# Layer norm, linear attention and a sign-weight feed-forward gate with residual

A Trainium2 kernel in raw Bass for eight cores, and a series of changes to it. Each change is traced through the code, then its result is given.

Each core owns 2,048 rows of one batch entry and first scans all 4,096 rows in 32 subtiles: VectorE and ScalarE normalise, TensorE transposes and projects keys and values, and `ps_kv` and `ps_ks` accumulate the attention sums. Two chunks of 1,024 rows then run 16 query units, the output projection, 64 up units and 64 down units, and a gate that forms silu of the down result, times the attention output, plus `x`. Query, up and down weights pass through the six slots of `wring`; ScalarE computes the signs in the first chunk and the sync queue stores them to `sgnS`, from which the second chunk reloads them. The five 32 KiB blocks of `big` and the eight PSUM banks are reused from phase to phase. Every ordering between engines and transfers is an explicit semaphore count.

## The inputs

The reference program's inputs, by name, type and shape, before any split over the cores:

~~~text
L0_attn_hidden_states: float32 [4, 4096, 2048]
L0_attn_Wq: float32 [2048, 2048]
L0_attn_bq: float32 [2048]
L0_attn_Wk: float32 [512, 2048]
L0_attn_bk: float32 [512]
L0_attn_Wv: float32 [512, 2048]
L0_attn_bv: float32 [512]
L0_attn_Wo: float32 [2048, 2048]
L0_ffn_up_weight: float32 [8192, 2048]
L0_ffn_down_weight: float32 [2048, 8192]
L0_ffn_up_scale: float32 [8192]
L0_ffn_down_scale: float32 [2048]
L0_ffn_output_scale: float32 [1]
~~~

## The kernel

This version passes the check below.

~~~python
import numpy as np
from contextlib import ExitStack
import concourse.bass as bass
import concourse.mybir as mybir
from concourse.bass_utils import run_bass_kernel_spmd
F32 = mybir.dt.float32
BF16 = mybir.dt.bfloat16
AF = mybir.ActivationFunctionType
ALU = mybir.AluOpType
B, S, DM, H, KVH, DH = 4, 4096, 2048, 16, 4, 8192
KD = KVH * 128
DC = DM // 128
HC = DH // 128
G = H // KVH
T = S // 2
CT = 1024
NCH = T // CT
NSUB = S // 128
NOWN = T // 128
NG = DM // 512
TB = CT // 512
TT = CT // 128
NW = 6
NR = 4
UNITS = H + HC + HC
U0 = H
D0 = H + HC
NP = DM // 512
JQ = HC // 4
KB32 = 32768
def is_signed(u):
    return U0 <= u < UNITS
def is_query(u):
    return u % UNITS < U0
def query_loads(u):
    return sum(1 for v in range(u % NW, u + 1, NW) if is_query(v))
def sign_loads(u):
    return sum(1 for v in range(u % NW, u + 1, NW) if not is_query(v) and not is_signed(v))
def sign_stores(u):
    return sum(1 for v in range(u % NW, u + 1, NW) if is_signed(v))
def build():
    nc = bass.Bass("TRN2", target_bir_lowering=False)
    def ext(name, shape, kind="ExternalInput", dt=F32):
        return nc.dram_tensor(name, shape, dt, kind=kind)
    x_own = ext("x_own", [T, DM])
    x_oth = ext("x_oth", [T, DM])
    wq_pre = ext("wq_pre", [H, 128, DM])
    wo_pre = ext("wo_pre", [NP, 128, H * 512])
    up_pre = ext("up_pre", [HC, 128, DM])
    dn_pre = ext("dn_pre", [HC, 128, DM])
    wk_cm = ext("wk_cm", [128, DC * KD])
    wv_cm = ext("wv_cm", [128, DC * KD])
    bq_d = ext("bq_t", [128, H])
    bk_d = ext("bk_r", [1, KD])
    bv_d = ext("bv_r", [1, KD])
    us_d = ext("us_t", [128, HC])
    ds_d = ext("ds_r", [1, DM])
    os_d = ext("os_r", [1, 1])
    y_d = ext("y", [T, DM], "ExternalOutput")
    sgnS = ext("sgnS", [2 * HC, 128, DM], "Internal", BF16)
    xnS = ext("xnS", [128, DC * CT], "Internal", BF16)
    sS = ext("sS", [T // 128, NP, 128, 512], "Internal", BF16)
    with ExitStack() as top:
        def sem(name):
            return top.enter_context(nc.semaphore(name))
        def sb(name, shape, dt):
            return top.enter_context(nc.sbuf_tensor(name, shape, dt))
        ident = sb("ident", [128, 128], BF16)
        kvb = sb("kvb", [128, KD], BF16)
        ksbc = sb("ksbc", [128, KVH * 128], BF16)
        ksf = sb("ksf", [128, KVH], F32)
        ones_b = sb("ones_b", [128, 128], BF16)
        ceps5 = sb("ceps5", [128, 1], F32)
        ceps6 = sb("ceps6", [128, 1], F32)
        bq_t = sb("bq_tb", [128, H], F32)
        usc = sb("uscb", [128, HC], F32)
        os_bc = sb("os_bc", [128, 1], F32)
        bn24 = [sb(f"bn24_{i}", [128, 6 * NG], F32) for i in range(4)]
        mv = [sb(f"mv{i}", [128, 2], F32) for i in range(4)]
        lnv = [sb(f"lnv{i}", [128, 1], F32) for i in range(4)]
        rstd = [sb(f"rstd{i}", [128, 1], F32) for i in range(4)]
        negmr = [sb(f"negmr{i}", [128, 1], F32) for i in range(4)]
        wring = [sb(f"wring{i}", [128, DM], BF16) for i in range(NW)]
        raw_slab = sb("raw_slab", [128, NR * DM], BF16)
        big = sb("big", [128, 5 * KB32 // 2], BF16)
        def part(slab, byte0, nbytes, dt):
            piece = slab[:, byte0 // 2:(byte0 + nbytes) // 2]
            return piece if dt == BF16 else piece.bitcast(dt)
        def blk(k, byte0, nbytes, dt):
            return part(big, k * KB32 + byte0, nbytes, dt)
        raw = [part(raw_slab, i * 4096, 4096, BF16) for i in range(NR)]
        kb = [part(raw_slab, i * 2048, 2048, F32) for i in range(2)]
        ke = [part(raw_slab, 4096 + i * 2048, 2048, F32) for i in range(2)]
        sk_t = [part(raw_slab, 8192 + i * 1024, 1024, BF16) for i in range(2)]
        v_t = [part(raw_slab, 10240 + i * 1024, 1024, BF16) for i in range(2)]
        bk_bc = part(raw_slab, 12288, 2048, F32)
        bv_bc = part(raw_slab, 14336, 2048, F32)
        x_t = [blk(0, i * 8192, 8192, F32) for i in range(4)]
        xn_tm = [blk(1, i * 4096, 4096, BF16) for i in range(4)]
        xo = [blk(1, 16384 + i * 4096, 4096, BF16) for i in range(4)]
        wkb = blk(2, 0, 16384, BF16)
        wvb = blk(2, 16384, 16384, BF16)
        xn_first = blk(4, 0, KB32, BF16)
        xn_second_tmp = blk(3, 0, KB32, BF16)
        xn_second = blk(0, 0, KB32, BF16)
        xnT = [xn_first, xn_second]
        attn_t = blk(2, 0, KB32, BF16)
        wo_sl = [blk(3, i * 16384, 16384, BF16) for i in range(2)]
        e_q = [blk(1, i * 2048, 2048, F32) for i in range(4)]
        r_q = [blk(1, 8192 + i * 2048, 2048, F32) for i in range(4)]
        sq_t = [blk(1, 16384 + i * 1024, 1024, BF16) for i in range(4)]
        lnn = [blk(1, 20480 + i * 2048, 2048, F32) for i in range(2)]
        rec = [blk(1, 24576 + i * 2048, 2048, F32) for i in range(2)]
        s_st = [blk(1, 28672 + i * 1024, 1024, BF16) for i in range(4)]
        HBLK = [[0, 1, 2, 3], [4, 1, 2, 3]]
        def hid(c, j):
            return blk(HBLK[c][j // 16], (j % 16) * 2048, 2048, BF16)
        EBLK = [4, 0]
        dsb = [[blk(EBLK[c], i * 2048, 2048, F32) for i in range(2)] for c in range(2)]
        tb = [[blk(EBLK[c], 4096 + i * 2048, 2048, F32) for i in range(8)] for c in range(2)]
        s_ld = [[blk(EBLK[c], 20480 + i * 1024, 1024, BF16) for i in range(4)] for c in range(2)]
        x_ld = [[blk(EBLK[c], 24576 + i * 2048, 2048, F32) for i in range(4)] for c in range(2)]
        with ExitStack() as pa:
            ps_tr = [pa.enter_context(nc.psum_tensor(f"ps_tr{i}", [128, DM], BF16))
                     for i in range(2)]
            ps_k = pa.enter_context(nc.psum_tensor("ps_k", [128, 512], F32))
            ps_v = pa.enter_context(nc.psum_tensor("ps_v", [128, 512], F32))
            ps_kv = pa.enter_context(nc.psum_tensor("ps_kv", [128, KD], F32))
            ps_ks = pa.enter_context(nc.psum_tensor("ps_ks", [128, KVH], F32))
        PS = [top.enter_context(nc.psum_tensor(f"psc{i}", [128, 512], F32)) for i in range(8)]
        RING = [PS[0:4], PS[4:8]]
        AUX = [PS[4:8], PS[0:4]]
        smalls_in = sem("smalls_in")
        ident_s = sem("ident_s")
        ones_s = sem("ones_s")
        wk_in = [sem(f"wk_in{i}") for i in range(4)]
        wv_in = [sem(f"wv_in{i}") for i in range(4)]
        x_in = [sem(f"x_in{i}") for i in range(4)]
        stats = sem("stats")
        aggr = sem("aggr")
        lnv_s = sem("lnv_s")
        rstd_s = sem("rstd_s")
        negmr_s = sem("negmr_s")
        xn_s = sem("xn_s")
        tr_s = sem("tr_s")
        fm_s = sem("fm_s")
        kps_s = sem("kps_s")
        vps_s = sem("vps_s")
        kb_s = sem("kb_s")
        kneg_s = sem("kneg_s")
        ke_s = sem("ke_s")
        sk_s = sem("sk_s")
        vt_s = sem("vt_s")
        kv_s = sem("kv_s")
        ksf_s = sem("ksf_s")
        kvb_s = sem("kvb_s")
        xn_out = sem("xn_out")
        xn_back = sem("xn_back")
        w_in = [sem(f"w_in{i}") for i in range(NW)]
        sg_in = [sem(f"sg_in{i}") for i in range(NW)]
        w_out = [sem(f"w_out{i}") for i in range(NW)]
        raw_in = [sem(f"raw_in{i}") for i in range(NR)]
        sgn_s = sem("sgn_s")
        unit_s = sem("unit_s")
        eq_s = sem("eq_s")
        rq_s = sem("rq_s")
        sq_s = sem("sq_s")
        nps_s = sem("nps_s")
        pm_s = sem("pm_s")
        lnn_s = sem("lnn_s")
        rec_s = sem("rec_s")
        attn_s = sem("attn_s")
        wo_in = [sem(f"wo_in{i}") for i in range(2)]
        wops_s = sem("wops_s")
        wev_s = sem("wev_s")
        s_out = [sem(f"s_out{i}") for i in range(4)]
        relu_s = sem("relu_s")
        dna_s = sem("dna_s")
        dsb_in = [sem(f"dsb_in{i}") for i in range(2)]
        s_in = [sem(f"s_in{i}") for i in range(4)]
        xr_in = [sem(f"xr_in{i}") for i in range(4)]
        tmul_s = sem("tmul_s")
        silu_s = sem("silu_s")
        gs_s = sem("gs_s")
        yadd_s = sem("yadd_s")
        y_out = [sem(f"y_out{i}") for i in range(8)]
        def xn_dst(st):
            if st < TT:
                return xn_first.rearrange("p (d t) -> p d t", d=DC)[:, :, st * 128:(st + 1) * 128]
            if st < NOWN:
                k = st - TT
                return xn_second_tmp.rearrange(
                    "p (d t) -> p d t", d=DC)[:, :, k * 128:(k + 1) * 128]
            return xo[st % 4].rearrange("p (d t) -> p d t", d=DC)
        def slot_free(e, u):
            if u >= NW:
                e.wait_ge(unit_s, u - NW + 1)
                if is_signed(u - NW):
                    e.wait_ge(w_out[u % NW], 16 * sign_stores(u - NW))
        def tensor_program(e):
            def transposes(st):
                e.wait_ge(xn_s, st + 1)
                if st == 0:
                    e.wait_ge(ident_s, 2)
                if st >= 2:
                    e.wait_ge(fm_s, st - 1)
                for dc in range(DC):
                    mm = e.transpose(ps_tr[st % 2][:, dc * 128:(dc + 1) * 128],
                                     xn_tm[st % 4][:, dc * 128:(dc + 1) * 128], ident[:])
                mm.then_inc(tr_s, 1)
            def kv_sum(st):
                p = st % 2
                e.wait_ge(sk_s, st + 1)
                e.wait_ge(vt_s, st + 1)
                if st == 0:
                    e.wait_ge(ones_s, 3)
                for kh in range(KVH):
                    first = st == 0 and kh == 0
                    final = st == NSUB - 1 and kh == KVH - 1
                    cols = slice(kh * 128, (kh + 1) * 128)
                    e.matmul(ps_kv[:, cols], sk_t[p][:, cols], v_t[p][:, cols],
                             start=first, stop=final, skip_group_check=True)
                    mm = e.matmul(ps_ks[:, kh:kh + 1], sk_t[p][:, cols], ones_b[:, 0:1],
                                  start=first, stop=final, skip_group_check=True)
                mm.then_inc(kv_s, 1)
            transposes(0)
            for st in range(NSUB):
                if st + 1 < NSUB:
                    transposes(st + 1)
                xd = xn_dst(st)
                e.wait_ge(fm_s, st + 1)
                if st >= 1:
                    e.wait_ge(kb_s, st)
                for dc in range(DC):
                    if st == 0 and dc % 4 == 0:
                        e.wait_ge(wk_in[dc // 4], 16)
                    mm = e.matmul(ps_k[:, :], xd[:, dc, :], wkb[:, dc * KD:(dc + 1) * KD],
                                  start=(dc == 0), stop=(dc == DC - 1))
                mm.then_inc(kps_s, 1)
                if st >= 1:
                    e.wait_ge(vt_s, st)
                for dc in range(DC):
                    if st == 0 and dc % 4 == 0:
                        e.wait_ge(wv_in[dc // 4], 16)
                    mm = e.matmul(ps_v[:, :], xd[:, dc, :], wvb[:, dc * KD:(dc + 1) * KD],
                                  start=(dc == 0), stop=(dc == DC - 1))
                mm.then_inc(vps_s, 1)
                if st >= 1:
                    kv_sum(st - 1)
            def weights_ready(c, u):
                g = c * UNITS + u
                if is_signed(g):
                    e.wait_ge(sgn_s, u - U0 + 1)
                elif is_query(g):
                    e.wait_ge(w_in[g % NW], 16 * query_loads(g))
                else:
                    e.wait_ge(sg_in[g % NW], 16 * sign_loads(g))
            def ring_unit(c, u):
                g = c * UNITS + u
                weights_ready(c, u)
                if u == 0 and c == 1:
                    e.wait_ge(xn_back, 16)
                if u < 2:
                    if c == 0:
                        e.wait_ge(fm_s, NSUB)
                    else:
                        e.wait_ge(tmul_s, 28)
                elif u - 2 < H:
                    e.wait_ge(rq_s, 2 * (c * H + u - 1))
                    e.wait_ge(eq_s, 2 * (c * H + u - 1))
                else:
                    e.wait_ge(relu_s, 2 * (c * HC + u - 1 - U0))
                for dc in range(DC):
                    for b in range(TB):
                        mm = e.matmul(RING[c][(u % 2) * 2 + b][:, :],
                                      wring[g % NW][:, dc * 128:(dc + 1) * 128],
                                      xnT[c][:, dc * CT + b * 512:dc * CT + (b + 1) * 512],
                                      start=(dc == 0), stop=(dc == DC - 1))
                mm.then_inc(unit_s, 1)
            def attn_tail(c, f):
                n = c * H + f
                kh = f // G
                cols = slice(kh * 128, (kh + 1) * 128)
                if f == 0 and c == 0:
                    e.wait_ge(kvb_s, 5)
                    e.wait_ge(kb_s, NSUB)
                    e.wait_ge(vt_s, NSUB)
                elif f == 0:
                    e.wait_ge(tmul_s, 32)
                for b in range(TB):
                    e.wait_ge(sq_s, 2 * n + b + 1)
                    if f >= 1:
                        e.wait_ge(lnn_s, 2 * (n - 1) + b + 1)
                    e.matmul(AUX[c][2 + b][:, :], ksbc[:, cols], sq_t[(f % 2) * 2 + b],
                             start=True, stop=True).then_inc(nps_s, 1)
                for b in range(TB):
                    if f >= 1:
                        e.wait_ge(attn_s, 2 * (n - 1) + b + 1)
                    e.matmul(AUX[c][b][:, :], kvb[:, cols], sq_t[(f % 2) * 2 + b],
                             start=True, stop=True).then_inc(pm_s, 1)
            def down_half(c, q, half):
                g = c * UNITS + D0 + q
                p, jq = q // JQ, q % JQ
                banks = AUX[c] if half == 0 else RING[c]
                if half == 0:
                    weights_ready(c, D0 + q)
                if p == 0:
                    e.wait_ge(relu_s, 2 * (c * HC + 4 * jq + 4))
                if jq == 0:
                    if p >= 1:
                        e.wait_ge(tmul_s, c * 32 + (p - 1) * 8 + half * 4 + 4)
                    elif half == 0:
                        e.wait_ge(wev_s, 32 * (c + 1))
                    else:
                        e.wait_ge(relu_s, 2 * HC * (c + 1))
                for jj in range(4):
                    j = jq * 4 + jj
                    h = hid(c, j)
                    for t in range(4):
                        col = (half * 4 + t) * 128
                        mm = e.matmul(banks[t][:, :], h[:, col:col + 128],
                                      wring[g % NW][:, jj * 512:(jj + 1) * 512],
                                      start=(j == 0), stop=(j == HC - 1))
                if half == 1:
                    mm.then_inc(unit_s, 1)
                elif jq == JQ - 1:
                    mm.then_inc(dna_s, 1)
            for c in range(NCH):
                for f in range(H):
                    ring_unit(c, f)
                    if c == 0 and f == 0:
                        kv_sum(NSUB - 1)
                    if f >= 1:
                        attn_tail(c, f - 1)
                ring_unit(c, U0)
                attn_tail(c, H - 1)
                ring_unit(c, U0 + 1)
                for nb in range(NP):
                    e.wait_ge(wo_in[nb % 2], 16 * (c * 2 + nb // 2 + 1))
                    for t in range(TT):
                        m = nb * TT + t
                        if m == 0:
                            e.wait_ge(attn_s, 2 * H * (c + 1))
                            e.wait_ge(lnn_s, 2 * H * (c + 1))
                        elif m >= 4:
                            e.wait_ge(wev_s, c * 32 + m - 3)
                        for h in range(H):
                            mm = e.matmul(AUX[c][m % 4][:, :],
                                          attn_t[:, h * CT + t * 128:h * CT + (t + 1) * 128],
                                          wo_sl[nb % 2][:, h * 512:(h + 1) * 512],
                                          start=(h == 0), stop=(h == H - 1))
                        mm.then_inc(wops_s, 1)
                for u in range(U0 + 2, D0):
                    ring_unit(c, u)
                for q in range(HC):
                    down_half(c, q, 0)
                    if q >= 1:
                        down_half(c, q - 1, 1)
                down_half(c, HC - 1, 1)
        def vector_program(e):
            def ln_stats(st):
                sl = st % 4
                e.wait_ge(x_in[sl], 16 * (st // 4 + 1))
                if st >= 4:
                    e.wait_ge(negmr_s, st - 3)
                    e.wait_ge(lnv_s, st - 3)
                for g in range(NG):
                    e.bn_stats(bn24[sl][:, g * 6:(g + 1) * 6],
                               x_t[sl][:, g * 512:(g + 1) * 512]).then_inc(stats, 1)
                e.wait_ge(stats, NG * (st + 1))
                e.bn_aggr(mv[sl][:], bn24[sl][:]).then_inc(aggr, 1)
            def ln_shift(st):
                sl = st % 4
                e.wait_ge(rstd_s, st + 1)
                if st >= 4:
                    e.wait_ge(xn_s, st - 3)
                e.scalar_tensor_tensor(negmr[sl][:], mv[sl][:, 0:1], -1.0, rstd[sl][:],
                                       ALU.mult, ALU.mult).then_inc(negmr_s, 1)
            def to_features(st):
                e.wait_ge(tr_s, st + 1)
                if st >= NOWN + 4:
                    e.wait_ge(vps_s, st - 3)
                e.tensor_copy(xn_dst(st), ps_tr[st % 2][:, :].rearrange(
                    "p (d t) -> p d t", d=DC)).then_inc(fm_s, 1)
            e.memset(ones_b[:], 1.0).then_inc(ones_s, 1)
            e.memset(ceps5[:], 1e-5).then_inc(ones_s, 1)
            e.memset(ceps6[:], 1e-6).then_inc(ones_s, 1)
            for st in range(3):
                ln_stats(st)
                ln_shift(st)
            to_features(0)
            for st in range(NSUB):
                p = st % 2
                if st + 1 < NSUB:
                    to_features(st + 1)
                if st + 3 < NSUB:
                    ln_stats(st + 3)
                e.wait_ge(kps_s, st + 1)
                if st == 0:
                    e.wait_ge(smalls_in, 16 * 5)
                if st >= 2:
                    e.wait_ge(sk_s, st - 1)
                e.tensor_tensor(kb[p], ps_k[:, :], bk_bc, ALU.add).then_inc(kb_s, 1)
                e.wait_ge(kb_s, st + 1)
                e.tensor_scalar_min(ke[p], kb[p], 0.0).then_inc(kneg_s, 1)
                if st + 3 < NSUB:
                    ln_shift(st + 3)
                e.wait_ge(ke_s, st + 1)
                if st >= 2:
                    e.wait_ge(kv_s, st - 1)
                e.scalar_tensor_tensor(sk_t[p], kb[p], 0.0, ke[p],
                                       ALU.max, ALU.add).then_inc(sk_s, 1)
                e.wait_ge(vps_s, st + 1)
                e.tensor_tensor(v_t[p], ps_v[:, :], bv_bc, ALU.add).then_inc(vt_s, 1)
            def q_act(c, f):
                n = c * H + f
                e.wait_ge(unit_s, c * UNITS + f + 1)
                for b in range(TB):
                    i = (f % 2) * 2 + b
                    if f >= 2:
                        e.wait_ge(sq_s, 2 * (n - 2) + b + 1)
                    if b == 1:
                        e.wait_ge(eq_s, 2 * n + 1)
                    e.tensor_scalar(r_q[i], RING[c][i][:, :], bq_t[:, f:f + 1], 0.0,
                                    ALU.add, ALU.max).then_inc(rq_s, 1)
                for b in range(TB):
                    i = (f % 2) * 2 + b
                    e.wait_ge(eq_s, 2 * n + 2 - b)
                    e.wait_ge(rq_s, 2 * n + b + 1)
                    if f >= 2:
                        e.wait_ge(pm_s, 2 * (n - 2) + b + 1)
                    e.scalar_tensor_tensor(sq_t[i], e_q[i], 1.0, r_q[i],
                                           ALU.min, ALU.add).then_inc(sq_s, 1)
            def attn_scale(c, f):
                n = c * H + f
                for b in range(TB):
                    e.wait_ge(rec_s, 2 * n + b + 1)
                    e.wait_ge(pm_s, 2 * n + b + 1)
                    e.tensor_tensor(attn_t[:, f * CT + b * 512:f * CT + (b + 1) * 512],
                                    AUX[c][b][:, :], rec[b], ALU.mult).then_inc(attn_s, 1)
            def relu(c, u):
                j = u - U0
                e.wait_ge(unit_s, c * UNITS + u + 1)
                if c == 1 and j == 0:
                    for k in range(8):
                        e.wait_ge(y_out[k], 16 * NP)
                if j == 16:
                    for k in range(4):
                        e.wait_ge(s_out[k], 16 * 8 * (c + 1))
                for b in range(TB):
                    e.tensor_scalar(hid(c, j)[:, b * 512:(b + 1) * 512],
                                    RING[c][(u % 2) * 2 + b][:, :], usc[:, j:j + 1], 0.0,
                                    ALU.mult, ALU.max).then_inc(relu_s, 1)
            def gate(c, p, half):
                grp = (c * NP + p) * 2 + half
                banks = AUX[c] if half == 0 else RING[c]
                if half == 0:
                    e.wait_ge(dna_s, c * NP + p + 1)
                    e.wait_ge(dsb_in[p % 2], 16 * (c * 2 + p // 2 + 1))
                else:
                    e.wait_ge(unit_s, c * UNITS + D0 + (p + 1) * JQ)
                for t in range(4):
                    k = half * 4 + t
                    if c * NP + p >= 1:
                        e.wait_ge(y_out[k], 16 * (c * NP + p))
                    e.tensor_tensor(tb[c][k], banks[t][:, :], dsb[c][p % 2],
                                    ALU.mult).then_inc(tmul_s, 1)
                for t in range(4):
                    k = half * 4 + t
                    e.wait_ge(silu_s, grp * 4 + t + 1)
                    e.wait_ge(s_in[t], 16 * (grp + 1))
                    e.tensor_tensor(tb[c][k], tb[c][k], s_ld[c][t],
                                    ALU.mult).then_inc(gs_s, 1)
                for t in range(4):
                    k = half * 4 + t
                    e.wait_ge(gs_s, grp * 4 + t + 1)
                    e.wait_ge(xr_in[t], 16 * (grp + 1))
                    e.tensor_tensor(tb[c][k], tb[c][k], x_ld[c][t],
                                    ALU.add).then_inc(yadd_s, 1)
            for c in range(NCH):
                for f in range(H):
                    q_act(c, f)
                    if c == 0 and f == 0:
                        e.wait_ge(kv_s, NSUB)
                        e.tensor_copy(kvb[:], ps_kv[:, :]).then_inc(kvb_s, 1)
                        e.tensor_copy(ksf[:], ps_ks[:, :]).then_inc(ksf_s, 1)
                        e.wait_ge(ksf_s, 1)
                        for kh in range(KVH):
                            e.tensor_scalar(ksbc[:, kh * 128:(kh + 1) * 128], ones_b[:],
                                            ksf[:, kh:kh + 1], None,
                                            ALU.mult).then_inc(kvb_s, 1)
                    if f >= 1:
                        attn_scale(c, f - 1)
                relu(c, U0)
                attn_scale(c, H - 1)
                for u in range(U0 + 1, D0):
                    relu(c, u)
                for p in range(NP):
                    gate(c, p, 0)
                    gate(c, p, 1)
        def scalar_program(e):
            def ln_rstd(st):
                sl = st % 4
                e.wait_ge(aggr, st + 1)
                if st >= 4:
                    e.wait_ge(negmr_s, st - 3)
                e.activation(lnv[sl][:], mv[sl][:, 1:2], AF.Ln, bias=ceps5[:]).then_inc(lnv_s, 1)
                e.wait_ge(lnv_s, st + 1)
                e.activation(rstd[sl][:], lnv[sl][:], AF.Exp, scale=-0.5).then_inc(rstd_s, 1)
            def ln_apply(st):
                sl = st % 4
                e.wait_ge(negmr_s, st + 1)
                if st >= 4:
                    e.wait_ge(tr_s, st - 3)
                e.activation(xn_tm[sl], x_t[sl], AF.Identity,
                             scale=rstd[sl][:], bias=negmr[sl][:]).then_inc(xn_s, 1)
            e.dma_start(bq_t[:], bq_d[:, :]).then_inc(smalls_in, 16)
            e.dma_start(usc[:], us_d[:, :]).then_inc(smalls_in, 16)
            e.dma_start(os_bc[:], os_d[0:1, :].broadcast_to([128, 1])).then_inc(smalls_in, 16)
            e.dma_start(bk_bc, bk_d[0:1, :].broadcast_to([128, KD])).then_inc(smalls_in, 16)
            e.dma_start(bv_bc, bv_d[0:1, :].broadcast_to([128, KD])).then_inc(smalls_in, 16)
            e.wait_ge(ones_s, 3)
            for st in range(3):
                ln_rstd(st)
                ln_apply(st)
            for st in range(NSUB):
                if st + 3 < NSUB:
                    ln_rstd(st + 3)
                e.wait_ge(kneg_s, st + 1)
                e.activation(ke[st % 2], ke[st % 2], AF.Exp).then_inc(ke_s, 1)
                if st + 3 < NSUB:
                    ln_apply(st + 3)
            def q_exp(c, f):
                n = c * H + f
                e.wait_ge(unit_s, c * UNITS + f + 1)
                if c == 0 and f == 0:
                    e.wait_ge(smalls_in, 16 * 5)
                for b in (1, 0):
                    i = (f % 2) * 2 + b
                    if f >= 2:
                        e.wait_ge(sq_s, 2 * (n - 2) + b + 1)
                    if b == 0:
                        e.wait_ge(rq_s, 2 * n + 1)
                    e.activation(e_q[i], RING[c][i][:, :], AF.Exp,
                                 bias=bq_t[:, f:f + 1]).then_inc(eq_s, 1)
            def recip(c, f):
                n = c * H + f
                for b in range(TB):
                    e.wait_ge(nps_s, 2 * n + b + 1)
                    if n >= 1:
                        e.wait_ge(rec_s, 2 * (n - 1) + b + 1)
                    e.activation(lnn[b], AUX[c][2 + b][:, :], AF.Ln,
                                 bias=ceps6[:]).then_inc(lnn_s, 1)
                for b in range(TB):
                    e.wait_ge(lnn_s, 2 * n + b + 1)
                    if n >= 1:
                        e.wait_ge(attn_s, 2 * (n - 1) + b + 1)
                    e.activation(rec[b], lnn[b], AF.Exp, scale=-1.0).then_inc(rec_s, 1)
            def sign(u):
                r = u - U0
                e.wait_ge(raw_in[r % NR], 16 * (r // NR + 1))
                slot_free(e, u)
                e.sign(wring[u % NW][:], raw[r % NR]).then_inc(sgn_s, 1)
            def silu(c, p, half):
                grp = (c * NP + p) * 2 + half
                for t in range(4):
                    k = half * 4 + t
                    e.wait_ge(tmul_s, grp * 4 + t + 1)
                    e.activation(tb[c][k], tb[c][k], AF.Silu, scale=os_bc[:]).then_inc(silu_s, 1)
            for c in range(NCH):
                for f in range(H):
                    q_exp(c, f)
                    if f >= 1:
                        recip(c, f - 1)
                    if c == 0 and f + NW >= U0:
                        sign(f + NW)
                recip(c, H - 1)
                if c == 0:
                    sign(U0 + NW)
                    sign(U0 + 1 + NW)
                for m in range(NP * TT):
                    i = c * 32 + m
                    e.wait_ge(wops_s, i + 1)
                    if i >= 4:
                        e.wait_ge(s_out[m % 4], 16 * (i // 4))
                    e.copy(s_st[m % 4], AUX[c][m % 4][:, :]).then_inc(wev_s, 1)
                if c == 0:
                    for u in range(U0 + 2 + NW, D0 + NW):
                        sign(u)
                for q in range(HC):
                    if q % JQ == JQ - 2:
                        silu(c, q // JQ, 0)
                    if c == 0 and q + NW < HC:
                        sign(D0 + q + NW)
                    if q % JQ == JQ - 1:
                        silu(c, q // JQ, 1)
        def gpsimd_program(e):
            def w_load(c, f):
                g = c * UNITS + f
                slot_free(e, g)
                e.dma_start(wring[g % NW][:], wq_pre[f, :, :]).then_inc(w_in[g % NW], 16)
            def wo_load(c, nb):
                if nb >= 2:
                    e.wait_ge(wops_s, c * 32 + (nb - 1) * TT)
                elif c == 0:
                    e.wait_ge(xn_out, 16)
                    e.wait_ge(vps_s, NOWN)
                else:
                    e.wait_ge(unit_s, UNITS)
                e.dma_start(wo_sl[nb % 2], wo_pre[nb, :, :]).then_inc(wo_in[nb % 2], 16)
            def raw_load(r):
                if r >= NR:
                    e.wait_ge(sgn_s, r - NR + 1)
                else:
                    e.wait_ge(kv_s, NSUB)
                src = up_pre[r, :, :] if r < HC else dn_pre[r - HC, :, :]
                e.dma_start(raw[r % NR], src).then_inc(raw_in[r % NR], 16)
            for i in range(4):
                cols = slice(i * 4 * KD, (i + 1) * 4 * KD)
                e.dma_start(wkb[:, cols], wk_cm[:, cols]).then_inc(wk_in[i], 16)
            e.memset(ident[:], 0.0).then_inc(ident_s, 1)
            e.wait_ge(ident_s, 1)
            e.affine_select(out=ident[:], in_=ident[:], compare_op=ALU.not_equal,
                            fill=1.0, base=0, pattern=[[-1, 128]],
                            channel_multiplier=1).then_inc(ident_s, 1)
            for i in range(4):
                cols = slice(i * 4 * KD, (i + 1) * 4 * KD)
                e.dma_start(wvb[:, cols], wv_cm[:, cols]).then_inc(wv_in[i], 16)
            for f in range(NW):
                w_load(0, f)
            wo_load(0, 0)
            wo_load(0, 1)
            for r in range(NR):
                raw_load(r)
            for f in range(NW, H):
                w_load(0, f)
            for r in range(NR, NR + 8):
                raw_load(r)
            wo_load(0, 2)
            wo_load(0, 3)
            for r in range(NR + 8, 2 * HC):
                raw_load(r)
            for f in range(NW):
                w_load(1, f)
            wo_load(1, 0)
            wo_load(1, 1)
            for f in range(NW, H):
                w_load(1, f)
            wo_load(1, 2)
            wo_load(1, 3)
        def sync_program(e):
            def x_load(st):
                sl = st % 4
                src = x_own if st < NOWN else x_oth
                r0 = (st % NOWN) * 128
                if st >= 4:
                    e.wait_ge(xn_s, st - 3)
                    e.wait_ge(aggr, st - 3)
                e.dma_start(x_t[sl], src[r0:r0 + 128, :]).then_inc(x_in[sl], 16)
            def sign_store(u):
                e.wait_ge(sgn_s, u - U0 + 1)
                e.dma_start(sgnS[u - U0, :, :], wring[u % NW][:]).then_inc(w_out[u % NW], 16)
            def sign_load(u):
                g = UNITS + u
                slot_free(e, g)
                e.wait_ge(w_out[u % NW], 16 * sign_stores(u))
                e.dma_start(wring[g % NW][:], sgnS[u - U0, :, :]).then_inc(sg_in[g % NW], 16)
            def unit_step(c, u):
                if c == 0:
                    sign_store(u)
                else:
                    sign_load(u)
            def s_store(c, m):
                nb, t = m // TT, m % TT
                e.wait_ge(wev_s, c * 32 + m + 1)
                e.dma_start(sS[c * TT + t, nb, :, :], s_st[m % 4]).then_inc(s_out[m % 4], 16)
            def rows(c, half, t):
                r0 = c * CT + (half * 4 + t) * 128
                return slice(r0, r0 + 128)
            def gate_loads(c, p, half):
                grp = (c * NP + p) * 2 + half
                cols = slice(p * 512, (p + 1) * 512)
                if p == 0 and half == 0:
                    e.wait_ge(unit_s, c * UNITS + D0)
                    for k in range(4):
                        e.wait_ge(s_out[k], 16 * 8 * (c + 1))
                if half == 0:
                    if c * NP + p >= 2:
                        e.wait_ge(tmul_s, (c * NP + p - 1) * 8)
                    e.dma_start(dsb[c][p % 2],
                                ds_d[0:1, cols].broadcast_to([128, 512])).then_inc(
                                    dsb_in[p % 2], 16)
                if grp >= 1:
                    e.wait_ge(yadd_s, grp * 4)
                for t in range(4):
                    e.dma_start(s_ld[c][t], sS[c * TT + half * 4 + t, p, :, :]).then_inc(
                        s_in[t], 16)
                    e.dma_start(x_ld[c][t], x_own[rows(c, half, t), cols]).then_inc(
                        xr_in[t], 16)
            def y_stores(c, p, half):
                grp = (c * NP + p) * 2 + half
                cols = slice(p * 512, (p + 1) * 512)
                for t in range(4):
                    k = half * 4 + t
                    e.wait_ge(yadd_s, grp * 4 + t + 1)
                    e.dma_start(y_d[rows(c, half, t), cols], tb[c][k]).then_inc(y_out[k], 16)
            for st in range(4):
                x_load(st)
            for st in range(NSUB):
                if st == NOWN:
                    e.wait_ge(fm_s, NOWN)
                    e.dma_start(xnS[:, :], xn_second_tmp).then_inc(xn_out, 16)
                if st + 4 < NSUB:
                    x_load(st + 4)
            for c in range(NCH):
                for u in range(U0, U0 + 8):
                    unit_step(c, u)
                for m in range(NP * TT):
                    s_store(c, m)
                for u in range(U0 + 8, D0):
                    unit_step(c, u)
                for q in range(HC):
                    p, jq = q // JQ, q % JQ
                    unit_step(c, D0 + q)
                    if jq == 6 and p >= 1:
                        y_stores(c, p - 1, 0)
                        gate_loads(c, p - 1, 1)
                    if jq == 9 and p >= 1:
                        y_stores(c, p - 1, 1)
                    if jq == 12:
                        gate_loads(c, p, 0)
                    if c == 0 and q == HC - 4:
                        e.wait_ge(unit_s, D0 + 3 * JQ + 4)
                        e.dma_start(xn_second, xnS[:, :]).then_inc(xn_back, 16)
                y_stores(c, NP - 1, 0)
                gate_loads(c, NP - 1, 1)
                y_stores(c, NP - 1, 1)
            for k in range(8):
                e.wait_ge(y_out[k], 16 * NP * NCH)
        with nc.Block() as block:
            block.tensor(tensor_program)
            block.vector(vector_program)
            block.scalar(scalar_program)
            block.gpsimd(gpsimd_program)
            block.sync(sync_program)
    return nc
def _host_layout(inputs):
    x = np.asarray(inputs["L0_attn_hidden_states"])
    Wq = np.asarray(inputs["L0_attn_Wq"])
    Wo = np.asarray(inputs["L0_attn_Wo"])
    up = np.asarray(inputs["L0_ffn_up_weight"])
    dn = np.asarray(inputs["L0_ffn_down_weight"])
    shared = dict(
        wq_pre=np.ascontiguousarray(
            Wq.reshape(H, 128, DC, 128).transpose(0, 3, 2, 1).reshape(H, 128, DM)),
        wo_pre=np.ascontiguousarray(
            Wo.reshape(NP, 512, H, 128).transpose(0, 3, 2, 1).reshape(NP, 128, H * 512)),
        up_pre=np.ascontiguousarray(
            up.reshape(HC, 128, DC, 128).transpose(0, 3, 2, 1).reshape(HC, 128, DM)),
        dn_pre=np.ascontiguousarray(
            dn.T.reshape(JQ, 4, 128, NP, 512).transpose(3, 0, 2, 1, 4).reshape(HC, 128, DM)),
        wk_cm=np.ascontiguousarray(
            np.asarray(inputs["L0_attn_Wk"]).T.reshape(DC, 128, KD)
            .transpose(1, 0, 2).reshape(128, DC * KD)),
        wv_cm=np.ascontiguousarray(
            np.asarray(inputs["L0_attn_Wv"]).T.reshape(DC, 128, KD)
            .transpose(1, 0, 2).reshape(128, DC * KD)),
        bq_t=np.ascontiguousarray(np.asarray(inputs["L0_attn_bq"]).reshape(H, 128).T),
        bk_r=np.ascontiguousarray(np.asarray(inputs["L0_attn_bk"]).reshape(1, KD)),
        bv_r=np.ascontiguousarray(np.asarray(inputs["L0_attn_bv"]).reshape(1, KD)),
        us_t=np.ascontiguousarray(
            np.asarray(inputs["L0_ffn_up_scale"]).reshape(HC, 128).T),
        ds_r=np.ascontiguousarray(
            np.asarray(inputs["L0_ffn_down_scale"]).reshape(1, DM)),
        os_r=np.ascontiguousarray(
            np.asarray(inputs["L0_ffn_output_scale"]).reshape(1, 1)),
    )
    in_maps = []
    for c in range(2 * B):
        b, h = c // 2, c % 2
        m = dict(shared)
        m["x_own"] = np.ascontiguousarray(x[b, h * T:(h + 1) * T])
        m["x_oth"] = np.ascontiguousarray(x[b, (1 - h) * T:(2 - h) * T])
        in_maps.append(m)
    return in_maps
def kernel(**inputs):
    in_maps = _host_layout(inputs)
    nc = build()
    res = run_bass_kernel_spmd(nc, in_maps, core_ids=list(range(2 * B)))
    y = np.empty((B, S, DM), dtype=np.float32)
    for c in range(2 * B):
        b, h = c // 2, c % 2
        y[b, h * T:(h + 1) * T] = res.results[c]["y"]
    return y
~~~

## The check

Each version is built for the chip and then run in the instruction-level simulator with its race detector on. The run must end, and the outputs must be finite and agree with the reference within bounds. A version can fail by a data race (a PSUM bank conflict among them), a semaphore race, a deadlock, NaN or inf, wrong values, a read of memory that it has not written, or a refusal by the build. The simulator fills memory that was never written with NaN and refuses most reads of bytes that still belong to an earlier tile.

## Change 1, to the kernel above

~~~diff
--- before.py
+++ after.py
@@ -5,6 +5,7 @@
 from concourse.bass_utils import run_bass_kernel_spmd
 F32 = mybir.dt.float32
 BF16 = mybir.dt.bfloat16
+F8 = mybir.dt.float8e4
 AF = mybir.ActivationFunctionType
 ALU = mybir.AluOpType
 B, S, DM, H, KVH, DH = 4, 4096, 2048, 16, 4, 8192
@@ -57,7 +58,7 @@
     ds_d = ext("ds_r", [1, DM])
     os_d = ext("os_r", [1, 1])
     y_d = ext("y", [T, DM], "ExternalOutput")
-    sgnS = ext("sgnS", [2 * HC, 128, DM], "Internal", BF16)
+    sgnS = ext("sgnS", [2 * HC, 128, DM], "Internal", F8)
     xnS = ext("xnS", [128, DC * CT], "Internal", BF16)
     sS = ext("sS", [T // 128, NP, 128, 512], "Internal", BF16)
     with ExitStack() as top:
@@ -81,6 +82,7 @@
         rstd = [sb(f"rstd{i}", [128, 1], F32) for i in range(4)]
         negmr = [sb(f"negmr{i}", [128, 1], F32) for i in range(4)]
         wring = [sb(f"wring{i}", [128, DM], BF16) for i in range(NW)]
+        sring = [w[:, 0:DM // 2].bitcast(F8) for w in wring]
         raw_slab = sb("raw_slab", [128, NR * DM], BF16)
         big = sb("big", [128, 5 * KB32 // 2], BF16)
         def part(slab, byte0, nbytes, dt):
@@ -270,10 +272,11 @@
                     e.wait_ge(eq_s, 2 * (c * H + u - 1))
                 else:
                     e.wait_ge(relu_s, 2 * (c * HC + u - 1 - U0))
+                tile = wring[g % NW] if is_query(g) else sring[g % NW]
                 for dc in range(DC):
                     for b in range(TB):
                         mm = e.matmul(RING[c][(u % 2) * 2 + b][:, :],
-                                      wring[g % NW][:, dc * 128:(dc + 1) * 128],
+                                      tile[:, dc * 128:(dc + 1) * 128],
                                       xnT[c][:, dc * CT + b * 512:dc * CT + (b + 1) * 512],
                                       start=(dc == 0), stop=(dc == DC - 1))
                 mm.then_inc(unit_s, 1)
@@ -319,7 +322,7 @@
                     for t in range(4):
                         col = (half * 4 + t) * 128
                         mm = e.matmul(banks[t][:, :], h[:, col:col + 128],
-                                      wring[g % NW][:, jj * 512:(jj + 1) * 512],
+                                      sring[g % NW][:, jj * 512:(jj + 1) * 512],
                                       start=(j == 0), stop=(j == HC - 1))
                 if half == 1:
                     mm.then_inc(unit_s, 1)
@@ -560,7 +563,7 @@
                 r = u - U0
                 e.wait_ge(raw_in[r % NR], 16 * (r // NR + 1))
                 slot_free(e, u)
-                e.sign(wring[u % NW][:], raw[r % NR]).then_inc(sgn_s, 1)
+                e.activation(sring[u % NW], raw[r % NR], AF.Sign, saturate=False).then_inc(sgn_s, 1)
             def silu(c, p, half):
                 grp = (c * NP + p) * 2 + half
                 for t in range(4):
@@ -659,12 +662,12 @@
                 e.dma_start(x_t[sl], src[r0:r0 + 128, :]).then_inc(x_in[sl], 16)
             def sign_store(u):
                 e.wait_ge(sgn_s, u - U0 + 1)
-                e.dma_start(sgnS[u - U0, :, :], wring[u % NW][:]).then_inc(w_out[u % NW], 16)
+                e.dma_start(sgnS[u - U0, :, :], sring[u % NW]).then_inc(w_out[u % NW], 16)
             def sign_load(u):
                 g = UNITS + u
                 slot_free(e, g)
                 e.wait_ge(w_out[u % NW], 16 * sign_stores(u))
-                e.dma_start(wring[g % NW][:], sgnS[u - U0, :, :]).then_inc(sg_in[g % NW], 16)
+                e.dma_start(sring[g % NW], sgnS[u - U0, :, :]).then_inc(sg_in[g % NW], 16)
             def unit_step(c, u):
                 if c == 0:
                     sign_store(u)
~~~

The sign weights move from BF16 to an FP8 format in `sgnS` and in `sring`, an FP8 view of the first half of each `wring` slot, and the sign instruction becomes an activation with `saturate=False`. Two things are to be checked: whether every writer and reader of a signed slot uses the same `sring` bytes and dtype, and whether `ring_unit` and `down_half` may multiply FP8 by BF16 operands exactly.

`sring` is `w[:, 0:DM // 2].bitcast(F8)`: 1,024 BF16 columns, or 2,048 bytes, hence 2,048 one-byte elements in a 4,096-byte slot. A signed slot is written by the activation in `sign` and, in the second chunk, by the transfer in `sign_load`; both name `sring`. Its readers are `sign_store`, `down_half` and `ring_unit`, whose `tile` is `sring[g % NW]` whenever `is_query(g)` is false. `sgnS` is F8 as well, so neither sync transfer casts. Query units fill and read the whole BF16 slot. The waits on `sgn_s`, `sg_in`, `w_out` and `unit_s` stand unchanged, so writers and readers agree.

The weights are -1, 0 and 1, each exact in `float8e4` and far from its range limit. They are the stationary operand against BF16 `xnT` in `ring_unit` and the moving operand against BF16 `hid` in `down_half`. A product with such a factor needs no bits beyond those of the BF16 value, and the Trainium skill's page "TensorE: Matmul & The Clock Gate" gives FP32 accumulation into PSUM. The sums equal those taken with BF16 signs.

Verdict: it passes the check.

Result: the version passed the check.

## Change 2, to the kernel above

~~~diff
--- before.py
+++ after.py
@@ -30,12 +30,8 @@
 KB32 = 32768
 def is_signed(u):
     return U0 <= u < UNITS
-def is_query(u):
-    return u % UNITS < U0
-def query_loads(u):
-    return sum(1 for v in range(u % NW, u + 1, NW) if is_query(v))
-def sign_loads(u):
-    return sum(1 for v in range(u % NW, u + 1, NW) if not is_query(v) and not is_signed(v))
+def dma_loads(u):
+    return sum(1 for v in range(u % NW, u + 1, NW) if not is_signed(v))
 def sign_stores(u):
     return sum(1 for v in range(u % NW, u + 1, NW) if is_signed(v))
 def build():
@@ -157,7 +153,6 @@
         xn_out = sem("xn_out")
         xn_back = sem("xn_back")
         w_in = [sem(f"w_in{i}") for i in range(NW)]
-        sg_in = [sem(f"sg_in{i}") for i in range(NW)]
         w_out = [sem(f"w_out{i}") for i in range(NW)]
         raw_in = [sem(f"raw_in{i}") for i in range(NR)]
         sgn_s = sem("sgn_s")
@@ -251,10 +246,8 @@
                 g = c * UNITS + u
                 if is_signed(g):
                     e.wait_ge(sgn_s, u - U0 + 1)
-                elif is_query(g):
-                    e.wait_ge(w_in[g % NW], 16 * query_loads(g))
                 else:
-                    e.wait_ge(sg_in[g % NW], 16 * sign_loads(g))
+                    e.wait_ge(w_in[g % NW], 16 * dma_loads(g))
             def ring_unit(c, u):
                 g = c * UNITS + u
                 weights_ready(c, u)
@@ -419,13 +412,11 @@
                     i = (f % 2) * 2 + b
                     if f >= 2:
                         e.wait_ge(sq_s, 2 * (n - 2) + b + 1)
-                    if b == 1:
-                        e.wait_ge(eq_s, 2 * n + 1)
                     e.tensor_scalar(r_q[i], RING[c][i][:, :], bq_t[:, f:f + 1], 0.0,
                                     ALU.add, ALU.max).then_inc(rq_s, 1)
                 for b in range(TB):
                     i = (f % 2) * 2 + b
-                    e.wait_ge(eq_s, 2 * n + 2 - b)
+                    e.wait_ge(eq_s, 2 * n + b + 1)
                     e.wait_ge(rq_s, 2 * n + b + 1)
                     if f >= 2:
                         e.wait_ge(pm_s, 2 * (n - 2) + b + 1)
@@ -535,12 +526,10 @@
                 e.wait_ge(unit_s, c * UNITS + f + 1)
                 if c == 0 and f == 0:
                     e.wait_ge(smalls_in, 16 * 5)
-                for b in (1, 0):
+                for b in range(TB):
                     i = (f % 2) * 2 + b
                     if f >= 2:
                         e.wait_ge(sq_s, 2 * (n - 2) + b + 1)
-                    if b == 0:
-                        e.wait_ge(rq_s, 2 * n + 1)
                     e.activation(e_q[i], RING[c][i][:, :], AF.Exp,
                                  bias=bq_t[:, f:f + 1]).then_inc(eq_s, 1)
             def recip(c, f):
@@ -664,7 +653,7 @@
                 g = UNITS + u
                 slot_free(e, g)
                 e.wait_ge(w_out[u % NW], 16 * sign_stores(u))
-                e.dma_start(wring[g % NW][:], sgnS[u - U0, :, :]).then_inc(sg_in[g % NW], 16)
+                e.dma_start(wring[g % NW][:], sgnS[u - U0, :, :]).then_inc(w_in[g % NW], 16)
             def unit_step(c, u):
                 if c == 0:
                     sign_store(u)
~~~

The query loads and sign loads of a ring slot now share `w_in`, counted by `dma_loads`, and `q_act` and `q_exp` both take the banks in ascending order without waiting on each other. Two things are to be checked: whether each `w_in[g % NW]` wait can be met only by the load it names, and whether `q_act` and `q_exp` may read one `RING` bank unordered.

Unit `g` uses slot `g % NW`, and 144 units per chunk is a multiple of 6. Pool issues query loads and sync issues sign loads, both after `slot_free`, which waits for `unit_s` at `u - NW + 1`. TensorE has by then finished unit `g - 6` and every earlier one, including their waits for loads. One load per slot is therefore in flight. On slot 0, `dma_loads` gives 1, 2, 3 for units 0, 6, 12, then 4, 5, 6 for 144, 150, 156 and 7 for 162. Each `w_in` wait names one load.

For `f` 0, `RING[0][0]` is 512 FP32 columns, one whole PSUM bank. Once `unit_s` reaches 1, `q_act` reads it with `tensor_scalar` on VectorE and `q_exp` reads it with `AF.Exp` on ScalarE, both with `b` 0 first. The `sq_s` waits begin at `f >= 2`. VectorE awaits `eq_s` only after its own two bank reads, and ScalarE awaits no `rq_s`.

The Trainium skill's page "PSUM — Partial Sum Buffer" counts two engines reading one bank and quadrant as a collision. These reads race, and on a chip they can return wrong data.

Verdict: it fails with a data race.

Result: the version failed with a data race.

~~~text
PsumBankConflict: PSUM bank conflict (core 0): Activation READ(psc0) and the earlier DVE READ(psc0) both use PSUM bank 0, partitions 0-31, and nothing orders them: the earlier instruction is DVE instruction #356 and engine Activation is only synchronized with DVE instructions through #353. Two engines may not access one 2048-byte PSUM bank within the same 32-partition quadrant at the same time, reads included and whether or not their bytes overlap (here partitions 0-127 on DVE and 0-127 on Activation): the bank is one single-ported RAM per partition and the hardware does not arbitrate. On trn2 the NEFF runs to completion and NRT reports TRAINIUM_NC_ERROR_TYPE_PSUM_COLLISION (NRT_EXEC_COMPLETED_WITH_ERR, code 1004), a colliding read can return corrupted data and a colliding Activation or DVE write is mostly dropped; measured for every pairing of a PE write, an Activation read or write and a DVE read or write in one block, clean across quadrants and across banks. Order the two with a semaphore wait, or put them on different banks. (neuron-cc's scheduler fences such pairs, in a pass concourse does not run; Tile serializes the accesses to each PSUM bank.)
[cut]
~~~

## Change 3, to the kernel above

~~~diff
--- before.py
+++ after.py
@@ -626,6 +626,7 @@
             for i in range(4):
                 cols = slice(i * 4 * KD, (i + 1) * 4 * KD)
                 e.dma_start(wvb[:, cols], wv_cm[:, cols]).then_inc(wv_in[i], 16)
+            e.wait_ge(fm_s, 8)
             for f in range(NW):
                 w_load(0, f)
             wo_load(0, 0)
@@ -640,11 +641,13 @@
             wo_load(0, 3)
             for r in range(NR + 8, 2 * HC):
                 raw_load(r)
-            for f in range(NW):
+            for f in range(NW + 2):
                 w_load(1, f)
             wo_load(1, 0)
+            for f in range(NW + 2, NW + 6):
+                w_load(1, f)
             wo_load(1, 1)
-            for f in range(NW, H):
+            for f in range(NW + 6, H):
                 w_load(1, f)
             wo_load(1, 2)
             wo_load(1, 3)
@@ -724,7 +727,8 @@
                     unit_step(c, D0 + q)
                     if jq == 6 and p >= 1:
                         y_stores(c, p - 1, 0)
-                        gate_loads(c, p - 1, 1)
+                        if c == 0:
+                            gate_loads(c, p - 1, 1)
                     if jq == 9 and p >= 1:
                         y_stores(c, p - 1, 1)
                     if jq == 12:
~~~

The Pool queue waits for `fm_s` before its first query loads, the second chunk's `w_load` and `wo_load` calls are reordered, and one `gate_loads` call becomes conditional on `c == 0`. Two things are to be checked: whether `s_in` and `xr_in` reach every count that `gate` waits for when `c` is 1, and whether each reordered load's wait is satisfied by work that needs no later load.

`gate` with `c` 1, `p` 0, `half` 1 has `grp` 9, so it waits for `s_in[t]` and `xr_in[t]` at 160. The first chunk loads groups 0 to 7, and `gate_loads(1, 0, 0)` at `q` 12 loads group 8: nine increments of 16 make 144. Group 9 was the call at `q` 22, now skipped by `if c == 0:`.

The sync queue goes on to `q` 25, where `y_stores(c, p - 1, 1)` waits for `yadd_s` at 37. Groups 0 to 8 supply 36. The 37th increment is VectorE's add in `gate(1, 0, 1)`, which stands after its wait for `s_in[0]` at 160. Only `gate_loads` raises `s_in`, and the next call on the sync queue is at `q` 28, behind the wait for 37. Sync waits for VectorE and VectorE for sync; TensorE then lacks sign loads and ScalarE lacks `tmul_s`.

The reordered Pool loads hold. `w_load(1, 6)` to `w_load(1, 11)` need `unit_s` at 145 to 150, reached by query units 0 to 5 of the second chunk, and both `wo_load` calls need 144. None needs a later load, but the deadlock stands.

Verdict: it deadlocks.

Result: the version deadlocked.

~~~text
DeadlockException: Deadlock detected!
simulate(): machine quiescent with 5 timeline(s) still parked — deadlock:
  Core 0: SP waits for DVE, DVE waits for SP.
  Core 0: SP is stuck at I-18562 (EventSemaphore, just before kernel.py:709): yadd_s (Sem190) is 36 and must be >= 37. DVE I-15372 (TensorTensor, kernel.py:478) would add 1, but comes 13 instructions after I-15359, where DVE is stuck; 27 more instructions would add to it.
  Core 0: DVE is stuck at I-15359 (EventSemaphore, just before kernel.py:472): s_in0 (Sem179) is 144 and must be >= 160. SP I-18582 (DMACopy, kernel.py:699) would add 16, but comes 20 instructions after I-18562, where SP is stuck; 3 more instructions would add to it.
[cut]
~~~

## Change 4, to the kernel above

~~~diff
--- before.py
+++ after.py
@@ -120,6 +120,12 @@
         tb = [[blk(EBLK[c], 4096 + i * 2048, 2048, F32) for i in range(8)] for c in range(2)]
         s_ld = [[blk(EBLK[c], 20480 + i * 1024, 1024, BF16) for i in range(4)] for c in range(2)]
         x_ld = [[blk(EBLK[c], 24576 + i * 2048, 2048, F32) for i in range(4)] for c in range(2)]
+        s_ld2 = [part(raw_slab, i * 1024, 1024, BF16) for i in range(4)]
+        x_ld2 = [part(raw_slab, 4096 + i * 2048, 2048, F32) for i in range(4)]
+        def gate_bufs(c, half):
+            if c == 1 and half == 1:
+                return s_ld2, x_ld2
+            return s_ld[c], x_ld[c]
         with ExitStack() as pa:
             ps_tr = [pa.enter_context(nc.psum_tensor(f"ps_tr{i}", [128, DM], BF16))
                      for i in range(2)]
@@ -475,7 +481,7 @@
                     k = half * 4 + t
                     e.wait_ge(gs_s, grp * 4 + t + 1)
                     e.wait_ge(xr_in[t], 16 * (grp + 1))
-                    e.tensor_tensor(tb[c][k], tb[c][k], x_ld[c][t],
+                    e.tensor_tensor(tb[c][k], tb[c][k], gate_bufs(c, half)[1][t],
                                     ALU.add).then_inc(yadd_s, 1)
             for c in range(NCH):
                 for f in range(H):
@@ -626,6 +632,7 @@
             for i in range(4):
                 cols = slice(i * 4 * KD, (i + 1) * 4 * KD)
                 e.dma_start(wvb[:, cols], wv_cm[:, cols]).then_inc(wv_in[i], 16)
+            e.wait_ge(fm_s, 8)
             for f in range(NW):
                 w_load(0, f)
             wo_load(0, 0)
@@ -640,11 +647,13 @@
             wo_load(0, 3)
             for r in range(NR + 8, 2 * HC):
                 raw_load(r)
-            for f in range(NW):
+            for f in range(NW + 2):
                 w_load(1, f)
             wo_load(1, 0)
+            for f in range(NW + 2, NW + 6):
+                w_load(1, f)
             wo_load(1, 1)
-            for f in range(NW, H):
+            for f in range(NW + 6, H):
                 w_load(1, f)
             wo_load(1, 2)
             wo_load(1, 3)
@@ -690,12 +699,14 @@
                     e.dma_start(dsb[c][p % 2],
                                 ds_d[0:1, cols].broadcast_to([128, 512])).then_inc(
                                     dsb_in[p % 2], 16)
-                if grp >= 1:
-                    e.wait_ge(yadd_s, grp * 4)
+                sl, xl = gate_bufs(c, half)
+                before = grp if c == 0 or grp == 8 else grp - 1
+                if before >= 1:
+                    e.wait_ge(yadd_s, before * 4)
                 for t in range(4):
-                    e.dma_start(s_ld[c][t], sS[c * TT + half * 4 + t, p, :, :]).then_inc(
+                    e.dma_start(sl[t], sS[c * TT + half * 4 + t, p, :, :]).then_inc(
                         s_in[t], 16)
-                    e.dma_start(x_ld[c][t], x_own[rows(c, half, t), cols]).then_inc(
+                    e.dma_start(xl[t], x_own[rows(c, half, t), cols]).then_inc(
                         xr_in[t], 16)
             def y_stores(c, p, half):
                 grp = (c * NP + p) * 2 + half
@@ -704,8 +715,14 @@
                     k = half * 4 + t
                     e.wait_ge(yadd_s, grp * 4 + t + 1)
                     e.dma_start(y_d[rows(c, half, t), cols], tb[c][k]).then_inc(y_out[k], 16)
-            for st in range(4):
-                x_load(st)
+            x_load(0)
+            e.wait_ge(wk_in[1], 16)
+            x_load(1)
+            e.wait_ge(wk_in[3], 16)
+            x_load(2)
+            e.wait_ge(wv_in[1], 16)
+            x_load(3)
+            e.wait_ge(wv_in[3], 16)
             for st in range(NSUB):
                 if st == NOWN:
                     e.wait_ge(fm_s, NOWN)
@@ -724,16 +741,20 @@
                     unit_step(c, D0 + q)
                     if jq == 6 and p >= 1:
                         y_stores(c, p - 1, 0)
-                        gate_loads(c, p - 1, 1)
+                        if c == 0:
+                            gate_loads(c, p - 1, 1)
                     if jq == 9 and p >= 1:
                         y_stores(c, p - 1, 1)
                     if jq == 12:
                         gate_loads(c, p, 0)
+                        if c == 1:
+                            gate_loads(c, p, 1)
                     if c == 0 and q == HC - 4:
                         e.wait_ge(unit_s, D0 + 3 * JQ + 4)
                         e.dma_start(xn_second, xnS[:, :]).then_inc(xn_back, 16)
                 y_stores(c, NP - 1, 0)
-                gate_loads(c, NP - 1, 1)
+                if c == 0:
+                    gate_loads(c, NP - 1, 1)
                 y_stores(c, NP - 1, 1)
             for k in range(8):
                 e.wait_ge(y_out[k], 16 * NP * NCH)
~~~

The second chunk's half-1 gate loads go to new buffers in `raw_slab` and are issued earlier, while the first `x_load` calls, the query loads and `wo_load` calls are re-timed. Two things are to be checked: whether `gate` reads the same `s` and `x` buffers that `gate_loads` filled, and whether `s_in[t]` and `xr_in[t]` identify each load when two groups may be in flight.

For `c` 1 and `half` 1, `gate_loads` takes `sl, xl = gate_bufs(c, half)` and fills `s_ld2[t]` from `sS[c * TT + half * 4 + t, p, :, :]`, that is tile 12 + `t`, and `x_ld2[t]` from the matching rows. In `gate`, the add reads `gate_bufs(c, half)[1][t]`, which is `x_ld2[t]`. The multiply still reads `s_ld[c][t]`. That buffer holds tile 8 + `t`, put there by `gate_loads(c, p, 0)`. Its next overwrite, at `jq == 12`, follows `y_stores(c, p - 1, 1)` on the sync queue, so the content is settled: rows 1536 to 2047 of each core are multiplied by the attention output of rows 1024 to 1535, for all four `p`.

As to the semaphores, groups 8 and 9 are issued back to back, both adding to `s_in[t]`, with waits for 144 and 160. The Trainium skill's page "DMA: Bandwidth & Descriptors" says early completions of the second transfer can fill the first one's count, so 144 by itself does not identify group 8. The wrong buffer remains: with every byte landed, a quarter of the output uses another token's factor.

Verdict: it gives wrong values.

Result: the version gave wrong values.

~~~text
output 0 (4, 4096, 2048): relative error 4.517e-02 (under 2e-2 is asked for); farthest at (0, 1598, 2029): -165.99610900878906 for -92.61480712890625
~~~

## Change 5, on top of change 1

~~~diff
--- before.py
+++ after.py
@@ -667,7 +667,7 @@
                 g = UNITS + u
                 slot_free(e, g)
                 e.wait_ge(w_out[u % NW], 16 * sign_stores(u))
-                e.dma_start(sring[g % NW], sgnS[u - U0, :, :]).then_inc(sg_in[g % NW], 16)
+                e.dma_start(wring[g % NW][:], sgnS[u - U0, :, :]).then_inc(sg_in[g % NW], 16)
             def unit_step(c, u):
                 if c == 0:
                     sign_store(u)
~~~

The destination of the transfer in `sign_load` becomes the whole BF16 `wring` slot in place of its FP8 view `sring`, while the source remains `sgnS`. Two things are to be checked: whether a transfer from `sgnS` to `wring` with these dtypes is allowed on the sync queue, and whether the bytes it leaves in the slot are those that `ring_unit` and `down_half` read through `sring`.

`sgnS` is declared with dtype `F8`, and `wring[g % NW][:]` is a BF16 tile of 128 by 2,048. The two sides of the transfer in `sign_load` have the same shape and different dtypes, so the transfer has to convert each element. `sign_load` is called through `unit_step` in `sync_program`, so it is issued from the sync queue. The Trainium skill's page "DMA: Bandwidth & Descriptors" ties a cast during a transfer to descriptors generated by GpSimd and says that this is enforced at build time. In the version it starts from, both sides were F8 and the transfer was a plain copy. Here the build meets a casting transfer on a queue that may not issue one.

The bytes would also be wrong. A converted row is 2,048 BF16 values in 4,096 bytes, while `ring_unit` and `down_half` read 2,048 one-byte elements in the first 2,048 bytes through `sring`. They would take halves of the first 1,024 BF16 values as FP8 weights. That fault would show only in the outputs, and construction comes first: the build refuses the instruction.

Verdict: the build refuses it.

Result: the version was refused by the build.

~~~text
ValueError: only gpsimd can initiate dmas that cast (dtypes that differ, or float32r to float32r), but attempted to cast in_=AP(tensor=DRamTensorHandle(name='sgnS', shape=VecI64([128, 128, 2048]), dtype=dt.float8e4, base_partition=0, manual_sbuf_range=None, manual_base_name=None, donated_from=None), offset=0, ap=[[2048, 128], [1, 2048]], const_val=None, runtime_checks=(), dep_tracking_offset=None) to out=AP(tensor=SBTensorHandle(name='wring4', shape=VecI64([128, 2048]), dtype=dt.bfloat16, base_partition=0, manual_sbuf_range=None, manual_base_name=None, donated_from=None), offset=0, ap=[[2048, 128], [1, 2048]], const_val=None, runtime_checks=(), dep_tracking_offset=None)
  line 748, in build: block.sync(sync_program)
  line 720, in sync_program: unit_step(c, u)
  line 675, in unit_step: sign_load(u)
[cut]
~~~

## Change 6, to the kernel above

~~~diff
--- before.py
+++ after.py
@@ -704,8 +704,14 @@
                     k = half * 4 + t
                     e.wait_ge(yadd_s, grp * 4 + t + 1)
                     e.dma_start(y_d[rows(c, half, t), cols], tb[c][k]).then_inc(y_out[k], 16)
-            for st in range(4):
-                x_load(st)
+            x_load(0)
+            e.wait_ge(wk_in[1], 16)
+            x_load(1)
+            e.wait_ge(wk_in[3], 16)
+            x_load(2)
+            e.wait_ge(wv_in[1], 16)
+            x_load(3)
+            e.wait_ge(wv_in[3], 16)
             for st in range(NSUB):
                 if st == NOWN:
                     e.wait_ge(fm_s, NOWN)
~~~

The first four `x_load` calls on the sync queue are spaced out by waits on `wk_in` and `wv_in`. Two things are to be checked: whether `wk_in[1]`, `wk_in[3]`, `wv_in[1]` and `wv_in[3]` reach 16 without any work that depends on a later sync instruction, and whether the `x_in` counts that `ln_stats` awaits match the order of the `x_load` calls.

`wk_in[1]`, `wk_in[3]`, `wv_in[1]` and `wv_in[3]` are each raised by one Pool transfer of 16. The eight transfers into `wkb` and `wvb` stand at the head of `gpsimd_program`. The only wait among them is `ident_s` at 1, which Pool's own `memset` raises. They read inputs and write `wkb` and `wvb` in block 2, which nothing has used before. No sync instruction is needed for any of the four counts, so each wait ends and the sync queue moves on. TensorE's waits for the same counts are unaffected, as a wait consumes nothing.

`x_load(0)` to `x_load(3)` still come in that order, each raising its own `x_in[sl]` to 16. `ln_stats(st)` waits for `16 * (st // 4 + 1)`, which is 16 for all four. `x_load(4)` follows the last new wait and still needs `xn_s` and `aggr` at 1, so subtile 0 has been consumed before its slot and semaphore are used again. VectorE may find a subtile later than before, but it waits for the count that names it. Nothing else in the loop changes, and the reads stay ordered after their loads.

Verdict: it passes the check.

Result: the version passed the check.
